# A change to a kernel

A Trainium2 kernel in raw Bass. Each change is traced through the code before it is run; then its result is given, and at the end why.

## The inputs

From the reference program:

~~~python
kernel_name = 'mk_decoder_preln_d2_seqx_r4_8694d9'
~~~

The reference program's inputs, by name, type and shape:

~~~text
x: float32 [8, 256, 256]
ctx_2048: float32 [8, 256, 512]
mask_BxS2_fk1: float32 [8, 256]
mask_BxS2_if0: int32 [8, 256]
L0_attn_Wq: float32 [256, 256]
L0_attn_Wk: float32 [256, 256]
L0_attn_Wv: float32 [256, 256]
L0_attn_Wo: float32 [256, 256]
L0_attn_bo: float32 [256]
L0_xattn_W_src: float32 [512, 512]
L0_xattn_b_src: float32 [512]
L0_xattn_W_tgt: float32 [256, 256]
L0_xattn_b_tgt: float32 [256]
L0_xattn_W_out: float32 [256, 512]
L0_xattn_b_out: float32 [256]
L0_ffn_w_router: float32 [256, 8]
L0_ffn_b_router: float32 [8]
L0_ffn_w1: float32 [8, 256, 1024]
L0_ffn_b1: float32 [8, 1024]
L0_ffn_w2: float32 [8, 1024, 256]
L0_ffn_b2: float32 [8, 256]
L1_attn_Wq: float32 [256, 256]
L1_attn_Wk: float32 [256, 256]
L1_attn_Wv: float32 [256, 256]
L1_attn_Wo: float32 [256, 256]
L1_xattn_W_in: float32 [256, 256]
L1_xattn_b_in: float32 [256]
L1_xattn_g_res: float32 [256]
L1_xattn_g_init: float32 [512]
L1_ffn_gate_w: float32 [8, 256]
L1_ffn_gate_b: float32 [8]
L1_ffn_expert_w: float32 [8, 256, 256]
L1_ffn_expert_b: float32 [8, 256]
~~~

## The kernel

This version passes the check below. Parts that the changes do not touch are left out, as marked.

~~~python
from contextlib import ExitStack
import concourse.bass as bass
from concourse import mybir
F32 = mybir.dt.float32
BF16 = mybir.dt.bfloat16
I32 = mybir.dt.int32
U32 = mybir.dt.uint32
ALU = mybir.AluOpType
ACT = mybir.ActivationFunctionType
X = mybir.AxisListType.X
P = 128
NB = 8
S = 256
TB = S // P
D = 256
DT = D // P
DC = 512
CT = DC // P
PAIRS = NB // 2
NE = 8
CAP = int(1.25 * NB * S / NE)
F = 1024
FT = F // P
XH, XD = 8, 32
# ... lines 25 to 33 left out
        self.sem, self.per = sem, per
# ... lines 35 to 38 left out
    def __init__(self, sems, per, first=0):
        self.sems, self.per, self.first = sems, per, first
# ... lines 41 to 43 left out
class OwnSignal:
    def __init__(self, sem, per):
        self.sem, self.per = sem, per
    def __call__(self, b, j=None):
        return self.sem, b[1] * self.per + (self.per if j is None else j)
class OwnHalfSignal:
    def __init__(self, sems, per):
        self.sems, self.per = sems, per
    def __call__(self, b, j=None):
        return self.sems[b[1]], self.per if j is None else j
def finish(eng, own):
    for s in own:
        for sem, count in [(s.sem, 2 * s.per)] if isinstance(s, OwnSignal) else [(x, s.per) for x in s.sems]:
            eng.wait_ge(sem, count)
            eng.sem_clear(sem)
def tile_of(b):
    i, h = b
    return i * (2 * TB) + h * TB
def decoder(nc, a):
    with ExitStack() as ctx:
        def sb(name, shape, dt=F32):
            return ctx.enter_context(nc.sbuf_tensor(name, shape, dt))
        def sem(name):
            return ctx.enter_context(nc.semaphore(name))
        g = {}
        bank = [[ctx.enter_context(nc.psum_tensor(f"bank{h}{k}", [P, 512], F32)) for k in range(4)]
                for h in range(2)]
        g["bank"] = bank
        g["x_all"] = sb("x_all", [P, NB * TB, D])
        g["depool_all"] = sb("depool_all", [P, NB * TB, D])
        g["choice_w"] = sb("choice_w", [P, NB * TB, 2])
        g["choice_row"] = sb("choice_row", [P, NB * TB, 2], U32)
        g["identf"] = sb("identf", [P, P])
        g["identb"] = sb("identb", [P, P], BF16)
# ... lines 78 to 82 left out
        g["s_l1"] = sem("layer1_constants_loaded")
        for name, per, first in (("sent", 64, 32), ("p_in", 32, 0), ("got_in", 64, 0)):
            g[name] = HalfSignal([sem(f"{name}{h}") for h in range(2)], per, first)
        g["slots"] = nc.dram_tensor("slots", (NE * CAP, D), F32, kind="Internal").ap()
        g["expert_rows"] = nc.dram_tensor("expert_rows", (NE * CAP, D), F32, kind="Internal").ap()
# ... lines 88 to 101 left out
def norm_stats(dve, x, stats, mv, var, got, b, scale_add=(1.0, LN_EPS)):
# ... lines 103 to 107 left out
        dve.bn_aggr(mv[h][:, t, :], stats[h][:, t, :]).then_inc(got["mv"].sem, 1)
    dve.wait_ge(*got["mv"](b))
    dve.tensor_scalar(var[h][:, :], mv[h][:, :, 1], *scale_add, ALU.mult, ALU.add).then_inc(got["var"].sem, 1)
def norm_apply(dve, x, xn, mv, rstd, got, b):
    h = b[1]
    dve.wait_ge(*got["rstd"](b))
    for t in range(TB):
        dve.tensor_scalar(xn[h][:, t, :], x(t), mv[h][:, t, 0:1], rstd[h][:, t:t + 1],
                          ALU.subtract, ALU.mult).then_inc(got["xn"].sem, 1)
def transpose_rows(pe, out, rows, ident, cols=DT):
    for c in range(cols):
        for t in range(TB):
            last = pe.transpose(out[:, c * S + t * P:c * S + (t + 1) * P], rows[:, t, c * P:(c + 1) * P], ident[:, :])
    return last
def layer0(nc, a, g, used):
    with ExitStack() as ctx:
        def sb(name, shape, dt=F32):
            return ctx.enter_context(nc.sbuf_tensor(name, shape, dt))
        def sb2(name, shape, dt=F32):
            return [sb(f"{name}{h}", shape, dt) for h in range(2)]
        def sem(name):
            used.append(ctx.enter_context(nc.semaphore(name)))
            return used[-1]
        def sig(name, per):
# ... lines 132 to 142 stand in the diff
        def norm_signals(name):
            return {"stats": own(name + "_stats", TB), "mv": own(name + "_mv", TB), "var": sig(name + "_var", 1),
                    "rstd": sig(name + "_rstd", 1), "xn": sig(name + "_xn", TB), "xt": sig(name + "_xt_psum", 1),
                    "xts": sig(name + "_xt", 1)}
        bank, x_all = g["bank"], g["x_all"]
        identf, identb = g["identf"], g["identb"]
        qv_w = sb("qv_w", [P, DT, 512])
        k_w = sb("k_w", [P, DT, D])
        lin_out_w = sb("lin_out_w", [P, DT, D])
        src_w = sb("src_w", [P, CT, 512])
        tgt_w = sb("tgt_w", [P, DT, D])
        out_w = sb("out_w", [P, 2 * DT, D])
        router_w = sb("router_w", [P, DT, NE])
# ... lines 156 to 160 left out
        router_b = sb("router_b", [P, NE])
        before = sb("before", [P, P])
        beforeb = sb("beforeb", [P, P], BF16)
        onesb = sb("onesb", [P, P], BF16)
        idle = sb("idle_a", [P, 6])
        mhalf = sb("mhalf", [P, TB])
        zeros = sb("zeros", [P, 1280])
        expert_ids = sb("expert_ids", [P, 4, NE])
# ... lines 169 to 174 stand in the diff
        krec, qrec = sb2("krec", [P, DT]), sb2("qrec", [P, TB])
        v_lin, kN = sb2("v_lin", [P, TB, D]), sb2("kN", [P, TB, D])
# ... lines 177 to 188 left out
        logit = sb2("logit", [P, TB, NE])
        top, topi = sb2("top", [P, TB, 8]), sb2("topi", [P, TB, 8], U32)
        topf = sb2("topf", [P, TB, 2])
        tope, tsum = sb2("tope", [P, TB, 8]), sb2("tsum", [P, TB])
        ntop = sb2("ntop", [P, TB])
        oneh = sb2("oneh", [P, TB, 2, NE])
        ohb = sb2("ohb", [P, TB, NE], BF16)
        carry = sb("carry", [P, NE])
        taken = sb2("taken", [P, TB, NE])
        posm, pos = sb2("posm", [P, TB, 2, NE]), sb2("pos", [P, TB, 2])
        keep, over = sb2("keep", [P, TB, 2]), sb2("over", [P, TB, 2])
        rowf, posc = sb2("rowf", [P, TB, 2]), sb2("posc", [P, TB, 2])
# ... lines 201 to 207 stand in the diff
        key_psum, qv_psum = sig("key_psum", 1), sig("qv_psum", TB)
        kmax_r, qmax_r = sig("kmax_r", 2), sig("qmax_r", 2)
        kexp, qexp, vlin_r = sig("kexp", DT), sig("qexp", TB), sig("vlin_r", TB)
# ... lines 211 to 213 left out
        rec_r, kvo_psum, kvo_r = own("rec_r", 3), sig("kvo_psum", 1), sig("kvo_r", DT)
        lin_psum, xb1 = sig("lin_psum", 1), sig("x_plus_lin_bias", 1)
        x1 = own("x1_ready", TB)
# ... lines 217 to 219 left out
        sc_psum, smax_r, nmax_r = turns("scores_psum", 4), own_turns("smax_r", 4), turns("nmax_r", 4)
        pexp, pT_psum, pT_a, pT_v = turns("pexp", 4 * GH), turns("probsT_psum", 4), turns("probsT_act", 4), turns("probsT_dve", 4)
# ... lines 222 to 247 stand in the diff
            (g["qkv_w"][:, :, 2 * D:3 * D], a["L1_attn_Wv"].rearrange(KT, p=P)), (g["attn_out_w"][:, :, :], a["L1_attn_Wo"].rearrange(KT, p=P)),
            (g["win_w"][:, :, :], a["L1_xattn_W_inT"].rearrange(KT, p=P)), (g["gate_w"][:, :, :], a["L1_ffn_gate_wT"].rearrange(KT, p=P)),
            (g["rope_cos"][:, :, :], a["c_cos"].rearrange("(t p) n -> p t n", p=P)),
            (g["rope_sin"][:, :, :], a["c_sin"].rearrange("(t p) n -> p t n", p=P)),
            (g["b_in"][:, :], a["L1_xattn_b_in"].partition_broadcast(P)), (g["gate_b"][:, :], a["L1_ffn_gate_b"].partition_broadcast(P)),
            (g["g_res"][:, :], a["L1_xattn_g_resC"]), (g["expert_b"][:, :, :], a["L1_ffn_expert_bC"]),
# ... lines 254 to 260 stand in the diff
        def _(sp):
            def load_src(n, h):
                sp.dma_start(src[h][:, :, :], a["ctxT"][bass.ds(n * DC, DC), :].rearrange("(c p) s -> p c s", p=P)).then_inc(src_in.sems[h], 16)
# ... lines 264 to 271 stand in the diff
                for h in range(2):
                    sp.wait_ge(*xq_r((i, h)))
                    sp.wait_ge(*xv_r((i, h)))
                    sp.wait_ge(*mb_r((i, h)))
                    load_src(i * 2 + (h + 2), h)
        @block.gpsimd
        def _(pool):
            pool.memset(zeros[:, :], 0.0).then_inc(s_zero, 1)
            pool.memset(mhalf[:, :], -0.5).then_inc(s_set, 1)
            pool.memset(onesb[:, :], 1.0).then_inc(s_set, 1)
            pool.memset(carry[:, :], 0.0).then_inc(s_set, 1)
            pool.iota(expert_ids[:, :, :], [[0, 4], [1, NE]], base=0, channel_multiplier=0,
                      allow_small_or_imprecise_dtypes=True).then_inc(s_set, 1)
            pool.wait_ge(s_zero, 1)
            for q in range(4):
# ... lines 287 to 299 stand in the diff
                    x = x_all[:, bass.ds(tile_of(b), TB), :]
                    pool.wait_ge(*N1["xn"](b))
                    pool.tensor_tensor(idle[:, 2 * 0 + b[1]:2 * 0 + b[1] + 1], mhalf[:, 0:1], mhalf[:, 0:1], ALU.add).then_inc(idle_r.sem, 1)
# ... lines 303 to 308 stand in the diff
                    pool.wait_ge(*src_in(b))
                    for t in range(TB):
                        pool.tensor_tensor(xv[h][:, t, :], vb[h][:, t, :], mask_col[h][:, t:t + 1].broadcast_to([P, D]),
                                           ALU.mult).then_inc(xv_r.sem, 1)
                for b in B:
                    x = x_all[:, bass.ds(tile_of(b), TB), :]
                    pool.wait_ge(*N2["xn"](b))
                    pool.tensor_tensor(idle[:, 2 * 1 + b[1]:2 * 1 + b[1] + 1], mhalf[:, 0:1], mhalf[:, 0:1], ALU.add).then_inc(idle_r.sem, 1)
# ... lines 317 to 354 stand in the diff
                    h = b[1]
                    act.wait_ge(*kmax_r(b))
                    for c in range(DT):
                        act.activation(kE[h][:, c, :], bank[h][1][:, c * S:(c + 1) * S], ACT.Exp, bias=kmax[h][:, c:c + 1],
                                       accum_out=ksum[h][:, c:c + 1]).then_inc(kexp.sem, 1)
                for b in B:
                    h = b[1]
                    act.wait_ge(*qmax_r(b))
                    for t in range(TB):
                        act.activation(qE[h][:, t, :], bank[h][2 + t][:, 0:D], ACT.Exp, bias=qmax[h][:, t:t + 1],
# ... lines 365 to 370 stand in the diff
                    evac(ctxT[b[1]][:, :, :].rearrange("p a c -> p (a c)"), bank[b[1]][2][:, :], [ctx_psum(b)], ctx_r.sem)
                for b in B:
                    evac(xnT[b[1]][:, :], bank[b[1]][2][:, :], [N2["xt"](b)], N2["xts"].sem)
                def exps(b, ch):
                    h = b[1]
                    act.wait_ge(*nmax_r(b, ch + 1))
                    for j in range(GH):
                        act.activation(probs[h][:, j, :], bank[h][j // 2][:, (j % 2) * S:(j % 2 + 1) * S], ACT.Exp,
                                       bias=nmax[h][:, ch, j:j + 1], scale=XD ** -0.5, accum_out=den[h][:, ch, j:j + 1]).then_inc(pexp.sems[h], 1)
# ... lines 380 to 385 left out
                for b in B:
# ... lines 387 to 405 stand in the diff
                for b in B:
                    h = b[1]
                    pe.wait_ge(*N1["xts"](b))
                    for c in range(DT):
                        for k in range(DT):
                            last = pe.matmul(bank[h][1][:, c * S:(c + 1) * S], k_w[:, k, c * P:(c + 1) * P],
                                             xnT[h][:, k * S:(k + 1) * S], start=(k == 0), stop=(k == DT - 1))
                    last.then_inc(key_psum.sem, 1)
                    for t in range(TB):
                        for k in range(DT):
# ... lines 416 to 421 stand in the diff
                    for t in range(TB):
                        for c in range(DT):
# ... lines 424 to 429 stand in the diff
                for b in B:
# ... lines 431 to 433 left out
                    for e in range(DT):
                        for t in range(TB):
# ... lines 436 to 441 stand in the diff
                    for d in range(DT):
                        for e in range(DT):
                            last = pe.matmul(bank[h][3][:, d * D:(d + 1) * D], ctxT[h][:, e, d * P:(d + 1) * P], lin_out_w[:, e, :],
# ... lines 445 to 470 left out
                    transpose_rows(pe, bank[b[1]][2], xn[b[1]], identf).then_inc(N2["xt"].sem, 1)
# ... lines 472 to 531 left out
                for b in B:
                    h = b[1]
                    pe.wait_ge(*updT_r(b))
                    for t in range(TB):
                        for k in range(2 * DT):
                            left = (xnT if k < DT else updT)[h]
                            last = pe.matmul(bank[h][1][:, t * D:(t + 1) * D], left[:, (k % DT) * S + t * P:(k % DT) * S + (t + 1) * P],
                                             out_w[:, k, :], start=(k == 0), stop=(k == 2 * DT - 1))
# ... lines 540 to 546 stand in the diff
                    for t in range(TB):
                        for k in range(DT):
# ... lines 549 to 579 stand in the diff
                    h = b[1]
# ... lines 581 to 586 stand in the diff
                    dve.tensor_copy(kN[h][:, :, :].rearrange("p t d -> p (t d)"), bank[h][1][:, :]).then_inc(kN_r.sem, 1)
                    dve.wait_ge(*qexp(b))
                    dve.reciprocal(krec[h][:, :], ksum[h][:, :]).then_inc(rec_r.sem, 1)
                    dve.reciprocal(qrec[h][:, :], qsum[h][:, :]).then_inc(rec_r.sem, 1)
                    dve.wait_ge(*rec_r(b, 2))
                    dve.tensor_scalar(qrec[h][:, :], qrec[h][:, :], 0.25 / D, None, ALU.mult).then_inc(rec_r.sem, 1)
                for b in B:
                    h = b[1]
                    dve.wait_ge(*kvo_psum(b))
                    for d in range(DT):
                        dve.tensor_scalar(kvo[h][:, d, :], bank[h][3][:, d * D:(d + 1) * D], krec[h][:, d:d + 1], None,
                                          ALU.mult).then_inc(kvo_r.sem, 1)
                for b in B:
                    h = b[1]
                    dve.wait_ge(*src_in(b))
                    dve.tensor_scalar(mask_bias[h][:, :], mask_row[h][:, :], 0.0, NEG, ALU.is_equal, ALU.mult).then_inc(mb_r.sem, 1)
                for b in B:
# ... lines 604 to 607 left out
                    for t in range(TB):
                        dve.scalar_tensor_tensor(xt(b)(t), bank[h][1][:, t * D:(t + 1) * D], qrec[h][:, t:t + 1], xt(b)(t),
                                                 ALU.mult, ALU.add).then_inc(x1.sem, 1)
                for b in B:
                    dve.wait_ge(*x1(b))
# ... lines 613 to 618 stand in the diff
                    for c in range(DT):
                        dve.scalar_tensor_tensor(xk[h][:, c, :], bank[h][0][:, c * S:(c + 1) * S], key_b[:, c:c + 1], mask_row[h][:, :],
                                                 ALU.add, ALU.mult).then_inc(xk_r.sem, 1)
                    dve.wait_ge(*xv_psum(b))
                    dve.tensor_tensor(vb[h][:, :, :], bank[h][3][:, :].rearrange("p (t d) -> p t d", t=TB),
                                      val_b[:, :].unsqueeze(1).broadcast_to([P, TB, D]), ALU.add).then_inc(vb_r.sem, 1)
                for b in B:
                    h = b[1]
                    dve.wait_ge(*xq_psum(b))
                    for c in range(DT):
                        dve.scalar_tensor_tensor(xq[h][:, c, :], bank[h][1][:, c * S:(c + 1) * S], tgt_b[:, c:c + 1], mask_row[h][:, :],
                                                 ALU.add, ALU.mult).then_inc(xq_r.sem, 1)
# ... lines 631 to 657 left out
                for b in B:
# ... lines 659 to 661 left out
                    x = x_all[:, bass.ds(tile_of(b), TB), :]
                    dve.tensor_tensor(x, bank[h][1][:, :].rearrange("p (t d) -> p t d", t=TB), x, ALU.add).then_inc(x2.sem, TB)
                for b in B:
                    dve.wait_ge(*x2(b))
# ... lines 666 to 732 stand in the diff
            return ctx.enter_context(nc.sbuf_tensor(name, shape, dt))
        def sb2(name, shape, dt=F32):
            return [sb(f"{name}{h}", shape, dt) for h in range(2)]
        def sem(name):
            used.append(ctx.enter_context(nc.semaphore(name)))
            return used[-1]
        def sig(name, per):
            return Signal(sem(name), per)
        def turns(name, per):
            return HalfSignal([sem(f"{name}{h}") for h in range(2)], per)
        bank, identf = g["bank"], g["identf"]
        w1, w2 = sb2("w1", [P, DT, F]), sb2("w2", [P, FT, D])
        b1, b2 = sb2("b1", [P, FT]), sb2("b2", [P, D])
        rows, rowsT = sb2("rows", [P, len(SLOTS), D]), sb2("rowsT", [P, DT, CAP])
# ... lines 747 to 750 left out
        g_init, mhalf = sb("g_init", [P, D]), sb("mhalf_m", [P, TB])
# ... lines 752 to 759 left out
        s_const, s_set, s_cast = sem("experts_constants_loaded"), sem("m_memsets_done"), sem("m_cast")
# ... lines 761 to 772 left out
        n_const = 16 * 3
        EDGE_J = 5
        block = ctx.enter_context(nc.Block())
        slots, expert_rows = g["slots"], g["expert_rows"]
# ... lines 777 to 838 left out
        def _(act):
            KT = "(c p) n -> p c n"
# ... lines 841 to 982 left out
def layer1(nc, a, g, used):
    with ExitStack() as ctx:
        def sb(name, shape, dt=F32):
            return ctx.enter_context(nc.sbuf_tensor(name, shape, dt))
        def sb2(name, shape, dt=F32):
            return [sb(f"{name}{h}", shape, dt) for h in range(2)]
        def sem(name):
            used.append(ctx.enter_context(nc.semaphore(name)))
            return used[-1]
        def sig(name, per):
            return Signal(sem(name), per)
        def turns(name, per):
            return HalfSignal([sem(f"{name}{h}") for h in range(2)], per)
        dve_own, early_own = [], []
        idle_r, idle_gr = OwnSignal(sem("pool_idle_b"), 1), OwnSignal(sem("pool_idle_gather"), 1)
        def own(name, per):
            dve_own.append(OwnSignal(sem(name), per))
            return dve_own[-1]
# ... lines 1001 to 1006 left out
        def norm_signals(name, own=own):
# ... lines 1008 to 1010 left out
        bank, x_all, identf, identb = g["bank"], g["x_all"], g["identf"], g["identb"]
        NG = RH // GH
# ... lines 1013 to 1016 left out
        mhalf = sb("mhalf_b", [P, TB])
        rows_i, wts = sb2("rows_i", [P, TB * 2], U32), sb2("wts", [P, TB, 2])
        got = sb2("got", [P, TB * 2, D])
        stats, mv = sb2("stats_b", [P, TB, 6]), sb2("mv_b", [P, TB, 2])
        var, rstd = sb2("var_b", [P, TB]), sb2("rstd_b", [P, TB])
        xn, xnT = sb2("xn_b", [P, TB, D]), sb2("xnT_b", [P, DT * S])
# ... lines 1023 to 1034 left out
        idle, idle_v = sb("idle", [P, 4]), sb("idle_v", [P, 2 * NG])
# ... lines 1036 to 1043 left out
        s_half, s_zero, s_set, s_const, s_cast = sem("minus_half_set"), sem("pads_zeroed"), sem("b_memsets_done"), sem("causal_loaded"), sem("causal_cast")
# ... lines 1045 to 1107 left out
            def body(i, last_turn):
                B, after = [(i, 0), (i, 1)], [(i + 1, 0), (i + 1, 1)]
                if not last_turn:
                    for b in after:
                        gather(b)
                for b in B:
                    power(var, rstd, N5["var"](b), N5["rstd"].sem, b)
                    x = x_all[:, bass.ds(tile_of(b), TB), :]
                    pool.wait_ge(*N5["xn"](b))
                    pool.tensor_tensor(idle[:, 2 + b[1]:3 + b[1]], mhalf[:, 0:1], mhalf[:, 0:1], ALU.add).then_inc(idle_r.sem, 1)
                    pool.tensor_tensor(x, x, g["depool_all"][:, bass.ds(tile_of(b), TB), :], ALU.add).then_inc(xd.sem, 1)
                for b in B:
                    power(var, rstd, N6["var"](b), N6["rstd"].sem, b)
                finish(pool, [idle_r])
                if not last_turn:
                    for b in after:
                        power(var, rstd, N4["var"](b), N4["rstd"].sem, b)
                    finish(pool, [idle_gr])
# ... lines 1126 to 1221 left out
                transpose_rows(pe, bank[b[1]][0], xn[b[1]], identf).then_inc(N4["xt"].sem, 1)
# ... lines 1223 to 1312 left out
                    transpose_rows(pe, bank[b[1]][k], xn[b[1]], identf).then_inc(N["xt"].sem, 1)
# ... lines 1314 to 1377 left out
            def xt(b):
                return lambda t: x_all[:, bass.ds(tile_of(b) + t, 1), :].rearrange("p a d -> p (a d)")
            def choices(b):
                h = b[1]
                dve.tensor_copy(rows_i[h][:, :].rearrange("p (t k) -> p t k", k=2), g["choice_row"][:, bass.ds(tile_of(b), TB), :]).then_inc(idx_r.sem, 1)
                dve.tensor_copy(wts[h][:, :, :], g["choice_w"][:, bass.ds(tile_of(b), TB), :]).then_inc(wts_r.sem, 1)
# ... lines 1384 to 1544 left out
    pos = np.arange(S, dtype=np.float32)
# ... lines 1546 to 1559 left out
    decay, first = float(np.exp(-dt)), float(np.exp(logp))
# ... lines 1561 to 1609 left out
~~~

## The check

Each version is built for the chip and then run in the instruction-level simulator with its race detector on. The run must end, and the outputs must be finite and agree with the reference within bounds. A version can fail by a data race, a semaphore race, a deadlock, NaN or inf, wrong values, a read of memory that it has not written, or a refusal by the build. The simulator fills memory that was never written with NaN and refuses most reads of bytes that still belong to an earlier tile. The race detector takes semaphore waits and drains, with what follows from them, as order. Queue order serves between TensorE's matmuls and transposes, except in the row-tile case below; on another engine it does not order a compute instruction's write after an earlier compute instruction's read, whatever the distance. It also counts as data races, when nothing orders them, two engines on one PSUM bank and 32-partition quadrant, reads included; two matmuls from different row tiles of one tiling mode into one bank and quadrant; and two Pool instructions in which different Q7 cores both read or both write the same 16 partitions, the cores being counted from each operand's start partition. A wait on an engine's compute instruction covers its earlier compute instructions. Most reads of SBUF or PSUM bytes last written under another tensor's name are refused, padding included.

## Change 1, to the kernel above

~~~diff
--- before.py
+++ after.py
@@ -132,11 +132,14 @@
             return Signal(sem(name), per)
         def turns(name, per):
             return HalfSignal([sem(f"{name}{h}") for h in range(2)], per)
-        dve_own = []
-        idle_r = OwnSignal(sem("pool_idle"), 3)
+        dve_own, late_own = [], []
+        idle_r, idle_sr = OwnSignal(sem("pool_idle"), 2), OwnSignal(sem("pool_idle_slots"), 1)
         def own(name, per):
             dve_own.append(OwnSignal(sem(name), per))
             return dve_own[-1]
+        def late(name, per):
+            late_own.append(OwnSignal(sem(name), per))
+            return late_own[-1]
         def own_turns(name, per):
             dve_own.append(OwnHalfSignal([sem(f"{name}{h}") for h in range(2)], per))
             return dve_own[-1]
@@ -169,6 +172,7 @@
         stats, mv = sb2("stats", [P, TB, 6]), sb2("mv", [P, TB, 2])
         var, rstd = sb2("var", [P, TB]), sb2("rstd", [P, TB])
         xn, xnT = sb2("xn", [P, TB, D]), sb2("xnT", [P, DT * S])
+        routed = sb2("routed", [P, TB, D])
         kE, qE = sb2("kE", [P, DT, S]), sb2("qE", [P, TB, D])
         kmax, ksum = sb2("kmax", [P, DT]), sb2("ksum", [P, DT])
         qmax, qsum = sb2("qmax", [P, TB]), sb2("qsum", [P, TB])
@@ -201,7 +205,8 @@
         slotf = sb2("slotf", [P, TB, 2])
         slot = sb2("slot", [P, 2 * TB], U32)
         wk, ws = sb2("wk", [P, TB, 2]), sb2("ws", [P, TB])
-        s_const, s_x, s_cast = sem("layer0_constants_loaded"), sem("x_loaded"), sem("constants_cast")
+        s_first, s_const, s_cast = sem("first_constants_loaded"), sem("layer0_constants_loaded"), sem("constants_cast")
+        s_x, s_rest = sem("first_x_loaded"), sem("other_x_loaded")
         s_zero, s_set = sem("zeros_set"), sem("memsets_done")
         src_in = HalfSignal([sem(f"src_loaded{h}") for h in range(2)], 48)
         N1, N2, N3 = norm_signals("n1"), norm_signals("n2"), norm_signals("n3")
@@ -222,26 +227,32 @@
         den_r, pnorm = own_turns("den_r", 4), turns("probs_normed", 4)
         updT_psum, updT_r = sig("updT_psum", 1), sig("updT_r", 1)
         xb2, xo_psum, x2 = sig("x_plus_out_bias", 1), sig("xout_psum", 1), own("x2_ready", TB)
-        lg_psum, lg_r, top_r, topi_r = sig("logit_psum", 1), own("logit_r", 1), own("top_r", TB), own("topi_r", TB)
-        topf_r, oh_r, ohb_r = own("topf_r", 2), own("oneh_r", 2 * TB), sig("ohb_r", 1)
-        cnt_psum, taken_r, carry_r = sig("count_psum", 1), own("taken_r", 1), own("carry_r", 1)
-        posm_r, pos_r, route_r = own("posm_r", 2), own("pos_r", 1), own("route_r", 8)
+        lg_psum, lg_r, top_r, topi_r = sig("logit_psum", 1), late("logit_r", 1), late("top_r", TB), late("topi_r", TB)
+        topf_r, oh_r, ohb_r = late("topf_r", 2), late("oneh_r", 2 * TB), sig("ohb_r", 1)
+        cnt_psum, taken_r, carry_r = sig("count_psum", 1), late("taken_r", 1), sig("carry_r", 1)
+        posm_r, pos_r, route_r = late("posm_r", 2), late("pos_r", 1), late("route_r", 8)
         texp, slot_r, ntop_r = sig("texp", TB), sig("slot_r", 1), sig("ntop_r", 1)
         sent = g["sent"]
-        wgt_r = own("weights_r", 5)
+        wgt_r = late("weights_r", 5)
         block = ctx.enter_context(nc.Block())
         def load(eng, out, src_ap, s, bc=False):
             eng.dma_start(out, src_ap.partition_broadcast(P) if bc else src_ap).then_inc(s, 16)
         KT = "(c p) n -> p c n"
-        const_loads = [
-            (qv_w[:, :, 0:D], a["L0_attn_Wq"].rearrange(KT, p=P)), (qv_w[:, :, D:2 * D], a["L0_attn_Wv"].rearrange(KT, p=P)),
-            (k_w[:, :, :], a["L0_attn_Wk"].rearrange(KT, p=P)), (lin_out_w[:, :, :], a["L0_attn_Wo"].rearrange(KT, p=P)),
-            (src_w[:, :, :], a["L0_xattn_W_srcT"].rearrange(KT, p=P)), (tgt_w[:, :, :], a["L0_xattn_W_tgtT"].rearrange(KT, p=P)),
-            (out_w[:, :, :], a["L0_xattn_W_outT"].rearrange(KT, p=P)), (router_w[:, :, :], a["L0_ffn_w_router"].rearrange(KT, p=P)),
+        sync_loads = [
+            (k_w[:, :, :], a["L0_attn_Wk"].rearrange(KT, p=P)), (qv_w[:, :, 0:D], a["L0_attn_Wq"].rearrange(KT, p=P)),
+            (qv_w[:, :, D:2 * D], a["L0_attn_Wv"].rearrange(KT, p=P)),
+        ]
+        first_loads = [
+            (identf[:, :], a["c_ident"]),
             (lin_b[:, :], a["L0_attn_bo"].partition_broadcast(P)), (val_b[:, :], a["L0_xattn_b_src"][D:2 * D].partition_broadcast(P)),
             (out_b[:, :], a["L0_xattn_b_out"].partition_broadcast(P)), (router_b[:, :], a["L0_ffn_b_router"].partition_broadcast(P)),
             (key_b[:, :], a["L0_xattn_b_srcC"][:, 0:DT]), (tgt_b[:, :], a["L0_xattn_b_tgtC"]),
-            (before[:, :], a["c_before"]), (identf[:, :], a["c_ident"]),
+        ]
+        const_loads = [
+            (lin_out_w[:, :, :], a["L0_attn_Wo"].rearrange(KT, p=P)),
+            (src_w[:, :, :], a["L0_xattn_W_srcT"].rearrange(KT, p=P)), (tgt_w[:, :, :], a["L0_xattn_W_tgtT"].rearrange(KT, p=P)),
+            (out_w[:, :, :], a["L0_xattn_W_outT"].rearrange(KT, p=P)), (router_w[:, :, :], a["L0_ffn_w_router"].rearrange(KT, p=P)),
+            (before[:, :], a["c_before"]),
         ]
         layer1_loads = [
             (g["qkv_w"][:, :, 0:D], a["L1_attn_Wq"].rearrange(KT, p=P)), (g["qkv_w"][:, :, D:2 * D], a["L1_attn_Wk"].rearrange(KT, p=P)),
@@ -254,7 +265,7 @@
             (g["expert_w"][:, :, :], a["L1_ffn_expert_wT"].rearrange(KT, p=P)),
         ]
         g["n_l1"] = 16 * len(layer1_loads)
-        n_const = 16 * len(const_loads)
+        n_first, n_const = 16 * len(sync_loads + first_loads), 16 * len(const_loads)
         x_tiles = a["x"].rearrange("(t p) d -> p t d", p=P)
         slots = g["slots"]
         @block.sync
@@ -264,8 +275,8 @@
                 sp.dma_start(mask_row[h][:, :], a["mask"][bass.ds(n * S, S)].partition_broadcast(P)).then_inc(src_in.sems[h], 16)
                 sp.dma_start(mask_col[h][:, :], a["maskC"][:, bass.ds(n * TB, TB)]).then_inc(src_in.sems[h], 16)
             sp.dma_start(x_all[:, 0:4, :], x_tiles[:, 0:4, :]).then_inc(s_x, 16)
-            for out, src_ap in const_loads[:8]:
-                sp.dma_start(out, src_ap).then_inc(s_const, 16)
+            for out, src_ap in sync_loads:
+                sp.dma_start(out, src_ap).then_inc(s_first, 16)
             for h in range(2):
                 load_src(h, h)
             with sp.Fori(0, PAIRS - 1) as i:
@@ -287,13 +298,25 @@
                 pool.dma_start(slots[q * 5 * P:(q + 1) * 5 * P, :].rearrange("(p r) d -> p (r d)", p=P),
                                zeros[:, :]).then_inc(sent.sems[q % 2], 16)
             pool.wait_ge(s_set, 4)
-            pool.wait_ge(s_const, n_const)
-            pool.wait_ge(s_x, 64)
+            pool.wait_ge(s_first, n_first)
+            pool.wait_ge(s_x, 16)
             def power(N, b):
                 pool.wait_ge(*N["var"](b))
                 pool.tensor_tensor(rstd[b[1]][:, :], var[b[1]][:, :], mhalf[:, :], ALU.pow).then_inc(N["rstd"].sem, 1)
-            with pool.Fori(0, PAIRS) as i:
-                B = [(i, 0), (i, 1)]
+            def to_slots(b):
+                h = b[1]
+                pool.wait_ge(*slot_r(b))
+                pool.wait_ge(sent.sems[0], sent.first)
+                pool.wait_ge(sent.sems[1], sent.first)
+                pool.tensor_tensor(idle[:, 4 + h:5 + h], mhalf[:, 0:1], mhalf[:, 0:1], ALU.add).then_inc(idle_sr.sem, 1)
+                for t in range(TB):
+                    for k in range(2):
+                        pool.indirect_dma_start(
+                            out=slots, out_offset=bass.IndirectOffsetOnAxis(ap=slot[h][:, 2 * t + k:2 * t + k + 1], axis=0),
+                            in_=routed[h][:, t, :], in_offset=None, bounds_check=NE * CAP - 1, oob_is_err=False,
+                        ).then_inc(sent.sems[h], 16)
+            def body(i, first_turn):
+                B, last = [(i, 0), (i, 1)], [(i - 1, 0), (i - 1, 1)]
                 for b in B:
                     power(N1, b)
                 for b in B:
@@ -303,6 +326,10 @@
                     pool.tensor_tensor(x, x, lin_b[:, :].unsqueeze(1).broadcast_to([P, TB, D]), ALU.add).then_inc(xb1.sem, 1)
                 for b in B:
                     power(N2, b)
+                if not first_turn:
+                    for b in last:
+                        to_slots(b)
+                    finish(pool, [idle_sr])
                 for b in B:
                     h = b[1]
                     pool.wait_ge(*vb_r(b))
@@ -317,38 +344,35 @@
                     pool.tensor_tensor(x, x, out_b[:, :].unsqueeze(1).broadcast_to([P, TB, D]), ALU.add).then_inc(xb2.sem, 1)
                 for b in B:
                     power(N3, b)
-                for b in B:
-                    h = b[1]
-                    pool.wait_ge(*slot_r(b))
-                    pool.wait_ge(sent.sems[0], sent.first)
-                    pool.wait_ge(sent.sems[1], sent.first)
-                    pool.tensor_tensor(idle[:, 2 * 2 + b[1]:2 * 2 + b[1] + 1], mhalf[:, 0:1], mhalf[:, 0:1], ALU.add).then_inc(idle_r.sem, 1)
-                    for t in range(TB):
-                        for k in range(2):
-                            pool.indirect_dma_start(
-                                out=slots, out_offset=bass.IndirectOffsetOnAxis(ap=slot[h][:, 2 * t + k:2 * t + k + 1], axis=0),
-                                in_=xn[h][:, t, :], in_offset=None, bounds_check=NE * CAP - 1, oob_is_err=False,
-                            ).then_inc(sent.sems[h], 16)
                 finish(pool, [idle_r])
+            body(0, True)
+            pool.wait_ge(s_rest, 48)
+            with pool.Fori(1, PAIRS) as i:
+                body(i, False)
+            for h in range(2):
+                to_slots((PAIRS - 1, h))
             for h in range(2):
                 pool.wait_ge(*sent((PAIRS - 1, h)))
         @block.scalar
         def _(act):
+            for out, src_ap in first_loads:
+                act.dma_start(out, src_ap).then_inc(s_first, 16)
+            for out, src_ap in const_loads:
+                act.dma_start(out, src_ap).then_inc(s_const, 16)
             for q in range(1, 4):
-                act.dma_start(x_all[:, 4 * q:4 * q + 4, :], x_tiles[:, 4 * q:4 * q + 4, :]).then_inc(s_x, 16)
-            for out, src_ap in const_loads[8:]:
-                act.dma_start(out, src_ap).then_inc(s_const, 16)
-            act.wait_ge(s_const, n_const)
-            act.activation(identb[:, :], identf[:, :], ACT.Copy).then_inc(s_cast, 1)
-            act.activation(beforeb[:, :], before[:, :], ACT.Copy).then_inc(s_cast, 1)
-            for out, src_ap in layer1_loads:
-                act.dma_start(out, src_ap).then_inc(g["s_l1"], 16)
+                act.dma_start(x_all[:, 4 * q:4 * q + 4, :], x_tiles[:, 4 * q:4 * q + 4, :]).then_inc(s_rest, 16)
             def evac(out, psum, waits, done):
                 for w in waits:
                     act.wait_ge(*w)
                 act.activation(out, psum, ACT.Copy).then_inc(done, 1)
-            with act.Fori(0, PAIRS) as i:
-                B = [(i, 0), (i, 1)]
+            def top_exps(b):
+                h = b[1]
+                act.wait_ge(*ntop_r(b))
+                for t in range(TB):
+                    act.activation(tope[h][:, t, :], top[h][:, t, :], ACT.Exp, bias=ntop[h][:, t:t + 1],
+                                   accum_out=tsum[h][:, t:t + 1]).then_inc(texp.sem, 1)
+            def body(i, first_turn):
+                B, last = [(i, 0), (i, 1)], [(i - 1, 0), (i - 1, 1)]
                 for b in B:
                     evac(xnT[b[1]][:, :], bank[b[1]][0][:, :], [N1["xt"](b)], N1["xts"].sem)
                 for b in B:
@@ -365,6 +389,9 @@
                                        accum_out=qsum[h][:, t:t + 1]).then_inc(qexp.sem, 1)
                     for t in range(TB):
                         act.activation(v_lin[h][:, t, :], bank[h][2 + t][:, D:2 * D], ACT.Copy).then_inc(vlin_r.sem, 1)
+                if not first_turn:
+                    for b in last:
+                        top_exps(b)
                 for b in B:
                     evac(qT[b[1]][:, :], bank[b[1]][0][:, :], [qT_psum(b)], qT_r.sem)
                 for b in B:
@@ -387,19 +414,32 @@
                     evac(updT[b[1]][:, :], bank[b[1]][2][:, :], [updT_psum(b)], updT_r.sem)
                 for b in B:
                     evac(xnT[b[1]][:, :], bank[b[1]][0][:, :], [N3["xt"](b)], N3["xts"].sem)
-                for b in B:
-                    h = b[1]
-                    act.wait_ge(*ntop_r(b))
-                    for t in range(TB):
-                        act.activation(tope[h][:, t, :], top[h][:, t, :], ACT.Exp, bias=ntop[h][:, t:t + 1],
-                                       accum_out=tsum[h][:, t:t + 1]).then_inc(texp.sem, 1)
+            body(0, True)
+            act.wait_ge(s_first, n_first)
+            act.wait_ge(s_const, n_const)
+            act.activation(identb[:, :], identf[:, :], ACT.Copy).then_inc(s_cast, 1)
+            act.activation(beforeb[:, :], before[:, :], ACT.Copy).then_inc(s_cast, 1)
+            for out, src_ap in layer1_loads:
+                act.dma_start(out, src_ap).then_inc(g["s_l1"], 16)
+            with act.Fori(1, PAIRS) as i:
+                body(i, False)
+            for h in range(2):
+                top_exps((PAIRS - 1, h))
         @block.tensor
         def _(pe):
-            pe.wait_ge(s_const, n_const)
-            pe.wait_ge(s_cast, 2)
+            pe.wait_ge(s_first, n_first)
             pe.wait_ge(s_set, 4)
-            with pe.Fori(0, PAIRS) as i:
-                B = [(i, 0), (i, 1)]
+            def counts(b):
+                h = b[1]
+                o = bank[h][0]
+                pe.wait_ge(*ohb_r(b))
+                pe.matmul(o[:, 0:NE], beforeb[:, :], ohb[h][:, 0, :], start=True, stop=True)
+                pe.matmul(o[:, NE:2 * NE], onesb[:, :], ohb[h][:, 0, :], start=True, stop=False)
+                pe.matmul(o[:, NE:2 * NE], beforeb[:, :], ohb[h][:, 1, :], start=False, stop=True)
+                pe.matmul(o[:, 2 * NE:3 * NE], onesb[:, :], ohb[h][:, 0, :], start=True, stop=False)
+                pe.matmul(o[:, 2 * NE:3 * NE], onesb[:, :], ohb[h][:, 1, :], start=False, stop=True).then_inc(cnt_psum.sem, 1)
+            def body(i, first_turn):
+                B, last_pair = [(i, 0), (i, 1)], [(i - 1, 0), (i - 1, 1)]
                 for b in B:
                     pe.wait_ge(*N1["xn"](b))
                     transpose_rows(pe, bank[b[1]][0], xn[b[1]], identf).then_inc(N1["xt"].sem, 1)
@@ -416,6 +456,9 @@
                             last = pe.matmul(bank[h][2 + t][:, :], xnT[h][:, k * S + t * P:k * S + (t + 1) * P],
                                              qv_w[:, k, :], start=(k == 0), stop=(k == DT - 1))
                         last.then_inc(qv_psum.sem, 1)
+                if not first_turn:
+                    for b in last_pair:
+                        counts(b)
                 for b in B:
                     h = b[1]
                     pe.wait_ge(*kexp(b))
@@ -424,6 +467,9 @@
                             last = pe.transpose(bank[h][1][:, t * D + c * P:t * D + (c + 1) * P],
                                                 kE[h][:, c, t * P:(t + 1) * P], identf[:, :])
                     last.then_inc(kN_psum.sem, 1)
+                if not first_turn:
+                    for b in last_pair:
+                        pe.wait_ge(*carry_r(b))
                 for b in B:
                     pe.wait_ge(*qexp(b))
                     transpose_rows(pe, bank[b[1]][0], qE[b[1]], identf).then_inc(qT_psum.sem, 1)
@@ -436,6 +482,8 @@
                             last = pe.matmul(bank[h][2][:, e * D:(e + 1) * D], v_lin[h][:, t, e * P:(e + 1) * P], kN[h][:, t, :],
                                              start=(t == 0), stop=(t == TB - 1))
                     last.then_inc(ctx_psum.sem, 1)
+                if first_turn:
+                    pe.wait_ge(s_const, n_const)
                 for b in B:
                     h = b[1]
                     pe.wait_ge(*ctx_r(b))
@@ -540,7 +588,7 @@
                     last.then_inc(xo_psum.sem, 1)
                 for b in B:
                     pe.wait_ge(*N3["xn"](b))
-                    transpose_rows(pe, bank[b[1]][0], xn[b[1]], identf).then_inc(N3["xt"].sem, 1)
+                    transpose_rows(pe, bank[b[1]][0], routed[b[1]], identf).then_inc(N3["xt"].sem, 1)
                 for b in B:
                     h = b[1]
                     pe.wait_ge(*N3["xts"](b))
@@ -549,31 +597,95 @@
                             last = pe.matmul(bank[h][2][:, t * NE:(t + 1) * NE], xnT[h][:, k * S + t * P:k * S + (t + 1) * P],
                                              router_w[:, k, :], start=(k == 0), stop=(k == DT - 1))
                     last.then_inc(lg_psum.sem, 1)
-                for b in B:
-                    h = b[1]
-                    o = bank[h][3]
-                    pe.wait_ge(*ohb_r(b))
-                    pe.matmul(o[:, 0:NE], beforeb[:, :], ohb[h][:, 0, :], start=True, stop=True)
-                    pe.matmul(o[:, NE:2 * NE], onesb[:, :], ohb[h][:, 0, :], start=True, stop=False)
-                    pe.matmul(o[:, NE:2 * NE], beforeb[:, :], ohb[h][:, 1, :], start=False, stop=True)
-                    pe.matmul(o[:, 2 * NE:3 * NE], onesb[:, :], ohb[h][:, 0, :], start=True, stop=False)
-                    pe.matmul(o[:, 2 * NE:3 * NE], onesb[:, :], ohb[h][:, 1, :], start=False, stop=True).then_inc(cnt_psum.sem, 1)
+            body(0, True)
+            pe.wait_ge(s_cast, 2)
+            with pe.Fori(1, PAIRS) as i:
+                body(i, False)
+            for h in range(2):
+                counts((PAIRS - 1, h))
         @block.vector
         def _(dve):
-            dve.wait_ge(s_x, 64)
-            dve.wait_ge(s_const, n_const)
+            dve.wait_ge(s_x, 16)
+            dve.wait_ge(s_first, n_first)
             dve.wait_ge(s_set, 4)
-            with dve.Fori(0, PAIRS) as i:
-                B = [(i, 0), (i, 1)]
-                def xt(b):
-                    return lambda t: x_all[:, bass.ds(tile_of(b) + t, 1), :].rearrange("p a d -> p (a d)")
+            def xt(b):
+                return lambda t: x_all[:, bass.ds(tile_of(b) + t, 1), :].rearrange("p a d -> p (a d)")
+            def logits(b):
+                h = b[1]
+                dve.wait_ge(*lg_psum(b))
+                dve.tensor_tensor(logit[h][:, :, :], bank[h][2][:, 0:TB * NE].rearrange("p (t e) -> p t e", t=TB),
+                                  router_b[:, :].unsqueeze(1).broadcast_to([P, TB, NE]), ALU.add).then_inc(lg_r.sem, 1)
+            def choose(b):
+                h = b[1]
+                dve.wait_ge(*lg_r(b))
+                for t in range(TB):
+                    dve.max(top[h][:, t, :], logit[h][:, t, :]).then_inc(top_r.sem, 1)
+                dve.wait_ge(*top_r(b))
+                for t in range(TB):
+                    dve.max_index(topi[h][:, t, :], top[h][:, t, :], logit[h][:, t, :]).then_inc(topi_r.sem, 1)
+                dve.tensor_scalar(ntop[h][:, :], top[h][:, :, 0], -1.0, None, ALU.mult).then_inc(ntop_r.sem, 1)
+                dve.wait_ge(*topi_r(b))
+                dve.tensor_copy(topf[h][:, :, :], topi[h][:, :, 0:2]).then_inc(topf_r.sem, 2)
+                dve.wait_ge(*topf_r(b))
+                for t in range(TB):
+                    for k in range(2):
+                        dve.tensor_scalar(oneh[h][:, t, k, :], expert_ids[:, 0, :], topf[h][:, t, k:k + 1], None,
+                                          ALU.is_equal).then_inc(oh_r.sem, 1)
+                dve.wait_ge(*oh_r(b))
+                dve.tensor_tensor(ohb[h][:, :, :], oneh[h][:, :, 0, :], oneh[h][:, :, 1, :], ALU.add).then_inc(ohb_r.sem, 1)
+            def slots_taken(b):
+                h = b[1]
+                dve.wait_ge(*cnt_psum(b))
+                dve.tensor_tensor(taken[h][:, :, :], bank[h][0][:, 0:TB * NE].rearrange("p (t e) -> p t e", t=TB),
+                                  carry[:, :].unsqueeze(1).broadcast_to([P, TB, NE]), ALU.add).then_inc(taken_r.sem, 1)
+                dve.wait_ge(*taken_r(b))
+                dve.tensor_tensor(carry[:, :], carry[:, :], bank[h][0][:, 2 * NE:3 * NE], ALU.add).then_inc(carry_r.sem, 1)
+                dve.wait_ge(*carry_r(b))
+            def places(b):
+                h = b[1]
+                for t in range(TB):
+                    dve.tensor_tensor(posm[h][:, t, :, :], oneh[h][:, t, :, :], taken[h][:, t, :].unsqueeze(1).broadcast_to([P, 2, NE]),
+                                      ALU.mult).then_inc(posm_r.sem, 1)
+                dve.wait_ge(*posm_r(b))
+                dve.tensor_reduce(pos[h][:, :, :], posm[h][:, :, :, :], X, ALU.add).then_inc(pos_r.sem, 1)
+                dve.wait_ge(*pos_r(b))
+                dve.tensor_scalar(keep[h][:, :, :], pos[h][:, :, :], float(CAP), None, ALU.is_lt).then_inc(route_r.sem, 1)
+                dve.tensor_scalar(over[h][:, :, :], pos[h][:, :, :], float(CAP), 4.0 * NE * CAP, ALU.is_ge, ALU.mult).then_inc(route_r.sem, 1)
+                dve.tensor_scalar(posc[h][:, :, :], pos[h][:, :, :], float(CAP - 1), None, ALU.min).then_inc(route_r.sem, 1)
+                dve.wait_ge(*route_r(b, 3))
+                dve.scalar_tensor_tensor(rowf[h][:, :, :], topf[h][:, :, :], float(CAP), posc[h][:, :, :], ALU.mult, ALU.add).then_inc(route_r.sem, 1)
+                dve.wait_ge(*route_r(b, 4))
+                dve.tensor_tensor(slotf[h][:, :, :], rowf[h][:, :, :], over[h][:, :, :], ALU.add).then_inc(route_r.sem, 1)
+                dve.wait_ge(*route_r(b, 5))
+                dve.tensor_copy(slot[h][:, :], slotf[h][:, :, :].rearrange("p t k -> p (t k)")).then_inc(slot_r.sem, 1)
+                dve.tensor_copy(g["choice_row"][:, bass.ds(tile_of(b), TB), :], rowf[h][:, :, :]).then_inc(route_r.sem, 1)
+                dve.wait_ge(*texp(b))
+                dve.reciprocal(ws[h][:, :], tsum[h][:, :]).then_inc(wgt_r.sem, 1)
+                dve.tensor_tensor(wk[h][:, :, :], tope[h][:, :, 0:2], keep[h][:, :, :], ALU.mult).then_inc(wgt_r.sem, 1)
+                dve.wait_ge(*wgt_r(b, 2))
+                dve.tensor_tensor(wk[h][:, :, :], wk[h][:, :, :], ws[h][:, :].unsqueeze(2).broadcast_to([P, TB, 2]), ALU.mult).then_inc(wgt_r.sem, 1)
+                dve.wait_ge(*wgt_r(b, 3))
+                dve.tensor_reduce(ws[h][:, :], wk[h][:, :, :], X, ALU.add).then_inc(wgt_r.sem, 1)
+                dve.wait_ge(*wgt_r(b, 4))
+                dve.tensor_scalar(ws[h][:, :], ws[h][:, :], 1e-6, None, ALU.max).then_inc(wgt_r.sem, 1)
+                dve.wait_ge(*wgt_r(b, 5))
+                dve.reciprocal(ws[h][:, :], ws[h][:, :]).then_inc(route_r.sem, 1)
+                dve.wait_ge(*route_r(b, 7))
+                dve.tensor_tensor(g["choice_w"][:, bass.ds(tile_of(b), TB), :], wk[h][:, :, :],
+                                  ws[h][:, :].unsqueeze(2).broadcast_to([P, TB, 2]), ALU.mult).then_inc(route_r.sem, 1)
+            def body(i, first_turn):
+                B, last_pair = [(i, 0), (i, 1)], [(i - 1, 0), (i - 1, 1)]
                 for b in B:
                     norm_stats(dve, xt(b), stats, mv, var, N1, b)
-                for b in B:
-                    dve.wait_ge(*sent(b, 0))
+                if not first_turn:
+                    for b in last_pair:
+                        logits(b)
+                for b in B:
                     norm_apply(dve, xt(b), xn, mv, rstd, N1, b)
                 for b in B:
                     h = b[1]
+                    if not first_turn:
+                        choose(last_pair[h])
                     dve.wait_ge(*key_psum(b))
                     dve.tensor_reduce(kmax[h][:, :], bank[h][1][:, :].rearrange("p (c s) -> p c s", c=DT), X, ALU.max, negate=True).then_inc(kmax_r.sem, 2)
                 for b in B:
@@ -581,6 +693,9 @@
                     for t in range(TB):
                         dve.wait_ge(*qv_psum(b, t + 1))
                         dve.tensor_reduce(qmax[h][:, t:t + 1], bank[h][2 + t][:, 0:D], X, ALU.max, negate=True).then_inc(qmax_r.sem, 1)
+                if not first_turn:
+                    for b in last_pair:
+                        slots_taken(b)
                 for b in B:
                     h = b[1]
                     dve.wait_ge(*kN_psum(b))
@@ -613,6 +728,9 @@
                     norm_stats(dve, xt(b), stats, mv, var, N2, b)
                 for b in B:
                     norm_apply(dve, xt(b), xn, mv, rstd, N2, b)
+                if not first_turn:
+                    for b in last_pair:
+                        places(b)
                 for b in B:
                     h = b[1]
                     dve.wait_ge(*xk_psum(b))
@@ -666,67 +784,19 @@
                     norm_stats(dve, xt(b), stats, mv, var, N3, b)
                 for b in B:
                     h = b[1]
-                    norm_apply(dve, xt(b), xn, mv, rstd, N3, b)
-                for b in B:
-                    h = b[1]
-                    dve.wait_ge(*lg_psum(b))
-                    dve.tensor_tensor(logit[h][:, :, :], bank[h][2][:, 0:TB * NE].rearrange("p (t e) -> p t e", t=TB),
-                                      router_b[:, :].unsqueeze(1).broadcast_to([P, TB, NE]), ALU.add).then_inc(lg_r.sem, 1)
-                    dve.wait_ge(*lg_r(b))
-                    for t in range(TB):
-                        dve.max(top[h][:, t, :], logit[h][:, t, :]).then_inc(top_r.sem, 1)
-                    dve.wait_ge(*top_r(b))
-                    for t in range(TB):
-                        dve.max_index(topi[h][:, t, :], top[h][:, t, :], logit[h][:, t, :]).then_inc(topi_r.sem, 1)
-                    dve.tensor_scalar(ntop[h][:, :], top[h][:, :, 0], -1.0, None, ALU.mult).then_inc(ntop_r.sem, 1)
-                    dve.wait_ge(*topi_r(b))
-                    dve.tensor_copy(topf[h][:, :, :], topi[h][:, :, 0:2]).then_inc(topf_r.sem, 2)
-                    dve.wait_ge(*topf_r(b))
-                    for t in range(TB):
-                        for k in range(2):
-                            dve.tensor_scalar(oneh[h][:, t, k, :], expert_ids[:, 0, :], topf[h][:, t, k:k + 1], None,
-                                              ALU.is_equal).then_inc(oh_r.sem, 1)
-                    dve.wait_ge(*oh_r(b))
-                    dve.tensor_tensor(ohb[h][:, :, :], oneh[h][:, :, 0, :], oneh[h][:, :, 1, :], ALU.add).then_inc(ohb_r.sem, 1)
-                for b in B:
-                    h = b[1]
-                    dve.wait_ge(*cnt_psum(b))
-                    dve.tensor_tensor(taken[h][:, :, :], bank[h][3][:, 0:TB * NE].rearrange("p (t e) -> p t e", t=TB),
-                                      carry[:, :].unsqueeze(1).broadcast_to([P, TB, NE]), ALU.add).then_inc(taken_r.sem, 1)
-                    dve.wait_ge(*taken_r(b))
-                    dve.tensor_tensor(carry[:, :], carry[:, :], bank[h][3][:, 2 * NE:3 * NE], ALU.add).then_inc(carry_r.sem, 1)
-                    for t in range(TB):
-                        dve.tensor_tensor(posm[h][:, t, :, :], oneh[h][:, t, :, :], taken[h][:, t, :].unsqueeze(1).broadcast_to([P, 2, NE]),
-                                          ALU.mult).then_inc(posm_r.sem, 1)
-                    dve.wait_ge(*posm_r(b))
-                    dve.tensor_reduce(pos[h][:, :, :], posm[h][:, :, :, :], X, ALU.add).then_inc(pos_r.sem, 1)
-                    dve.wait_ge(*pos_r(b))
-                    dve.wait_ge(*carry_r(b))
-                    dve.tensor_scalar(keep[h][:, :, :], pos[h][:, :, :], float(CAP), None, ALU.is_lt).then_inc(route_r.sem, 1)
-                    dve.tensor_scalar(over[h][:, :, :], pos[h][:, :, :], float(CAP), 4.0 * NE * CAP, ALU.is_ge, ALU.mult).then_inc(route_r.sem, 1)
-                    dve.tensor_scalar(posc[h][:, :, :], pos[h][:, :, :], float(CAP - 1), None, ALU.min).then_inc(route_r.sem, 1)
-                    dve.wait_ge(*route_r(b, 3))
-                    dve.scalar_tensor_tensor(rowf[h][:, :, :], topf[h][:, :, :], float(CAP), posc[h][:, :, :], ALU.mult, ALU.add).then_inc(route_r.sem, 1)
-                    dve.wait_ge(*route_r(b, 4))
-                    dve.tensor_tensor(slotf[h][:, :, :], rowf[h][:, :, :], over[h][:, :, :], ALU.add).then_inc(route_r.sem, 1)
-                    dve.wait_ge(*route_r(b, 5))
-                    dve.tensor_copy(slot[h][:, :], slotf[h][:, :, :].rearrange("p t k -> p (t k)")).then_inc(slot_r.sem, 1)
-                    dve.tensor_copy(g["choice_row"][:, bass.ds(tile_of(b), TB), :], rowf[h][:, :, :]).then_inc(route_r.sem, 1)
-                    dve.wait_ge(*texp(b))
-                    dve.reciprocal(ws[h][:, :], tsum[h][:, :]).then_inc(wgt_r.sem, 1)
-                    dve.tensor_tensor(wk[h][:, :, :], tope[h][:, :, 0:2], keep[h][:, :, :], ALU.mult).then_inc(wgt_r.sem, 1)
-                    dve.wait_ge(*wgt_r(b, 2))
-                    dve.tensor_tensor(wk[h][:, :, :], wk[h][:, :, :], ws[h][:, :].unsqueeze(2).broadcast_to([P, TB, 2]), ALU.mult).then_inc(wgt_r.sem, 1)
-                    dve.wait_ge(*wgt_r(b, 3))
-                    dve.tensor_reduce(ws[h][:, :], wk[h][:, :, :], X, ALU.add).then_inc(wgt_r.sem, 1)
-                    dve.wait_ge(*wgt_r(b, 4))
-                    dve.tensor_scalar(ws[h][:, :], ws[h][:, :], 1e-6, None, ALU.max).then_inc(wgt_r.sem, 1)
-                    dve.wait_ge(*wgt_r(b, 5))
-                    dve.reciprocal(ws[h][:, :], ws[h][:, :]).then_inc(route_r.sem, 1)
-                    dve.wait_ge(*route_r(b, 7))
-                    dve.tensor_tensor(g["choice_w"][:, bass.ds(tile_of(b), TB), :], wk[h][:, :, :],
-                                      ws[h][:, :].unsqueeze(2).broadcast_to([P, TB, 2]), ALU.mult).then_inc(route_r.sem, 1)
+                    dve.wait_ge(*sent(b, 0))
+                    norm_apply(dve, xt(b), routed, mv, rstd, N3, b)
                 finish(dve, dve_own)
+                if not first_turn:
+                    finish(dve, late_own)
+            body(0, True)
+            dve.wait_ge(s_rest, 48)
+            with dve.Fori(1, PAIRS) as i:
+                body(i, False)
+            last_pair = [(PAIRS - 1, 0), (PAIRS - 1, 1)]
+            for step in (logits, choose, slots_taken, places):
+                for b in last_pair:
+                    step(b)
 def experts(nc, a, g, used):
     with ExitStack() as ctx:
         def sb(name, shape, dt=F32):
~~~

### Trace

1. The hunks in order.
 - Signals: `late_own` is added; `idle_r` drops to 2 per half and `idle_sr` (1) is new.
 - Buffers and load semaphores: `routed` is new, 2 x 2 KiB per partition. `s_first`, `s_const`, `s_x`, `s_rest` split the loads.
 - Routing signals become `late`, and `carry_r` becomes a `sig`.
 - Load lists are split into `sync_loads`, `first_loads`, `const_loads`.
 - Pool, scalar, tensor and vector bodies are peeled (turn 0, then `Fori(1, PAIRS)`). The routing of pair i-1 moves into body i, and pair 3 is routed after the loop.
 - `counts` moves from bank 3 to bank 0. N3 writes `routed` instead of `xn`, and the `sent(b, 0)` wait moves from N1 to N3.

2. Load counts. `sync_loads` has 3 entries and `first_loads` 7, so `n_first` = 160: SP issues 3 and scalar 7. `const_loads` has 6, so 96, all from scalar. `s_x` gets one DMA (16) and `s_rest` three (48). Every wait is for the full sum. The totals match.

3. Does a reader run before its constant arrives? `k_w`, `qv_w`, `identf`: tensor waits `s_first`. `lin_b`, `out_b`: pool waits it. `val_b`, `key_b`, `tgt_b`, `router_b`: vector waits it. `lin_out_w` is tensor's first use of a `const_loads` tensor in the printed order, and `if first_turn: pe.wait_ge(s_const, n_const)` stands before it; `src_w`, `tgt_w`, `out_w`, `router_w` come later on the same queue. Turn 0 touches `x_all` tiles 0..3, which `s_x` covers. Vector and pool both wait `s_rest` at 48 before turn 1. Closed.

4. Are `identb` and `beforeb` read in turn 0? They are now written after scalar's `body(0, True)`, and tensor waits `s_cast` only after its own. `beforeb` is read in `counts`, first run in body 1, after that wait. The printed transposes all use `identf`. The probability transposes are left out. Scores put four [128,256] blocks in two fp32 banks, so their transposes take 1024 fp32 columns, two banks, which fits `pT_a` and `pT_v` evacuating one each with fp32 data. That suggests `identf`, but the line is not printed, so this stays a residual risk.

5. Bank 0 under `counts`. In body i, tensor writes N1 transposes to bank 0, scalar evacuates, and tensor passes `N1["xts"]` for both halves before the key matmuls. `counts` comes after them, so scalar's read is done. Vector then reads bank 0 in `taken` and in the `carry` update, which increments `carry_r`. Tensor waits `carry_r` for both halves of pair i-1 before `qT` overwrites bank 0. In body 1 the counts are 1 and 2, in body 3 they are 5 and 6, if `Signal` counts pairs monotonically as its other uses imply. `taken` precedes `carry` on vector, so that wait covers both reads.

6. Bank 2 under `logits`. Vector reads bank 2 of pair i-1 at the start of body i; tensor next writes bank 2 in the qv matmuls. Those follow `N1["xts"]`, which follows `N1["xn"]`, raised by vector after both `logits`. The overlap is excluded. After the loop, `counts` on bank 0 follows N3's `xts` wait.

7. `counts` accumulation: each start matmul clears bits over the bank, but each group finishes before the next starts, so a finished sum keeps its data, as the Trainium skill's PSUM page says that only bits are cleared.

8. `routed` and `slot` against the indirect DMAs. `sent(b, 0)` is 32 + 64i. In body 0 it needs only the two zeroing DMAs per half. In body 1 it is 96: the zeroing plus four scatters of pair 0. In body 3 it is 224. So `routed` is rewritten only after the preceding pair's scatters. `slot` of pair i-1 is rewritten in body i's `places`; the scatters that read its old content were waited for at N3 of body i-1. `places` for pair 3 follows body 3's wait. `xn` no longer feeds a DMA, so the wait removed at N1 guards nothing there. Pool's final wait is 32 + 256 = 288, the exact total.

9. Deadlock? Body 1, vector: N1 stats, `logits`, N1 apply (needs pool's power, first in pool's body), `choose`, key and qv maxima, `slots_taken`. Tensor reaches `counts` after key and qv, needing `ohb_r` from `choose`; both are earlier. Scalar does `top_exps` after kE and qE, needing `ntop_r`, also from `choose`. `places` needs `texp`: supplied. Pool's `to_slots` needs `slot_r` from `places`, which follows N2 apply; pool's N2 power precedes `to_slots`. N3's `sent` wait needs those scatters, issued with no dependence on N3. No cycle.

10. Self-cleared semaphores. `idle_r`: N1 two and N2 two, finish waits 4. `idle_sr`: two, finish waits 2, skipped in turn 0, when none were raised. Late ones per half: `logit_r` 1, `top_r` 2, `topi_r` 2, `topf_r` 2, `oneh_r` 4, `taken_r` 1, `posm_r` 2, `pos_r` 1, `route_r` 8, `weights_r` 5; the increments in the functions match. All are cleared in bodies 1..3 by their sole user, vector, so pair 3 restarts from zero. `carry_r` is no longer cleared and tensor waits on it monotonically. No increment is unordered with a clear.

11. Small same-engine reuse. `carry` is updated after `taken_r`, and read for half 1 after `carry_r` of half 0. `top` is rewritten after `texp`, which covers scalar's read and, through `ntop_r`, vector's. `slotf`'s read precedes a `route_r` increment that finish waits for. `ohb` is rewritten after `cnt_psum`. `tope` and `tsum` are overwritten after the next `ntop_r`, later than vector's reads. Each is ordered.

12. Space: 4 KiB per partition and three semaphores more; the full total cannot be formed, growth is small. New operands are existing operation forms on SBUF or a bank already used.

13. Weighing: no printed line yields a fault. The riskiest new access is `counts` in bank 0, closed by `N1["xts"]` before it and `pe.wait_ge(*carry_r(b))` after it. The unprinted use of `identb` is the remaining doubt. The forecast is a pass.

Verdict before the run: it passes the check (chance of passing: 83 in 100).

### Result

The version passed the check.

## Why change 1 passed

A near version failed with a data race:

~~~text
PsumBankConflict: PSUM bank conflict (core 0): DVE READ(bank03) and the earlier Activation READ(bank03) both use PSUM bank 3, partitions 0-31, and nothing orders them: the earlier instruction is Activation instruction #105 and engine DVE is only synchronized with Activation instructions through #97.
Prior Instruction I-480 : ACT Activation out=[dt.float32@v_lin0_set+256:[[512, 128], [1, 256]]] in=[dt.float32@bank03_set+256:[[512, 128], [1, 256]], 0, 1, 0] func=ActivationFunctionType.Copy  update:S[vlin_r]++1
[cut]
~~~

From that version to this one:

~~~diff
--- before.py
+++ after.py
@@ -637,8 +637,9 @@
                 h = b[1]
                 dve.wait_ge(*cnt_psum(b))
-                dve.tensor_tensor(taken[h][:, :, :], bank[h][3][:, 0:TB * NE].rearrange("p (t e) -> p t e", t=TB),
+                dve.tensor_tensor(taken[h][:, :, :], bank[h][0][:, 0:TB * NE].rearrange("p (t e) -> p t e", t=TB),
                                   carry[:, :].unsqueeze(1).broadcast_to([P, TB, NE]), ALU.add).then_inc(taken_r.sem, 1)
                 dve.wait_ge(*taken_r(b))
-                dve.tensor_tensor(carry[:, :], carry[:, :], bank[h][3][:, 2 * NE:3 * NE], ALU.add).then_inc(carry_r.sem, 1)
+                dve.tensor_tensor(carry[:, :], carry[:, :], bank[h][0][:, 2 * NE:3 * NE], ALU.add).then_inc(carry_r.sem, 1)
+                dve.wait_ge(*carry_r(b))
             def places(b):
                 h = b[1]
@@ -649,5 +650,4 @@
                 dve.tensor_reduce(pos[h][:, :, :], posm[h][:, :, :, :], X, ALU.add).then_inc(pos_r.sem, 1)
                 dve.wait_ge(*pos_r(b))
-                dve.wait_ge(*carry_r(b))
                 dve.tensor_scalar(keep[h][:, :, :], pos[h][:, :, :], float(CAP), None, ALU.is_lt).then_inc(route_r.sem, 1)
                 dve.tensor_scalar(over[h][:, :, :], pos[h][:, :, :], float(CAP), 4.0 * NE * CAP, ALU.is_ge, ALU.mult).then_inc(route_r.sem, 1)
~~~

`slots_taken` runs on the vector engine after the qmax reductions, when scalar may still be copying `bank[h][2 + t][:, D:2 * D]` into `v_lin`; for `t` = 1 that is bank 3. Here it reads `bank[h][0]`, the bank that `counts` writes with `o = bank[h][0]`.

Bank 0 is ordered on both sides. Scalar's N1 evacuation ends before tensor's wait on `N1["xts"]`, `counts` follows, and vector waits `cnt_psum`. Scalar's next bank 0 read waits for `qT_psum`, and tensor writes qT only after `pe.wait_ge(*carry_r(b))`.

The near version read bank 3 in both `slots_taken` lines. The message names the pair: vector's read of bank03 and the scalar copy to `v_lin0` that raises `vlin_r`. Vector was synchronized with scalar only "through #97", and the copy is #105. `counts` is not in the near diff, so it already wrote bank 0 and the values read were also wrong (not run).

The deciding rule is the check's: two engines on one bank and quadrant, reads included. The Trainium skill's PSUM page gives the same rule for the chip.

The same hunk moves `dve.wait_ge(*carry_r(b))` into `slots_taken`, so half 1 reads `carry` after half 0's update; the near version lacked that (not run).

The trace in hindsight. The forecast was right. Step 5 decided it: `N1["xts"]` before `counts` and `carry_r` before qT fence bank 0. Step 11 also closes the `carry` read between halves. One clause of step 5 is false: tensor waits `N1["xts"]` of half 1 only after half 0's key and qv matmuls, not before the key matmuls of both halves. Both waits still precede `counts`, so the step's conclusion holds.

Recounted and agreeing: 160, 96, 16 and 48 for the loads; 96, 224 and 288 for `sent`; eight for `route_r` and five for `weights_r`.

Step 4 rested on a guess about left-out probability transposes ("That suggests `identf`"); the pass settles that no unwritten `identb` was read in turn 0. Step 5's counts and step 8's values rest on the left-out `Signal` and `HalfSignal` bodies, as step 5 states with "if `Signal` counts pairs monotonically".

To carry over. When a PSUM result moves to another bank inside a pipelined body, check that writer and reader name the same bank, and that every other engine's read of it is ordered before the new read and after it.
